# A change to a kernel

A Trainium2 kernel in Tile for eight cores. Each change is traced through the code before it is run; then its result is given, and at the end why.

## The inputs

From the reference program:

~~~python
kernel_name = 'mk_macaron_d2_jaxref_r8_78617c'
~~~

The reference program's inputs, by name, type and shape, before any split over the cores:

~~~text
L0_attn_x: bfloat16 [8, 512, 128]
L0_attn_Wq: bfloat16 [128, 128]
L0_attn_bq: bfloat16 [128]
L0_attn_Wk: bfloat16 [128, 128]
L0_attn_bk: bfloat16 [128]
L0_attn_Wv: bfloat16 [128, 128]
L0_attn_bv: bfloat16 [128]
L0_attn_Wo: bfloat16 [128, 128]
L0_attn_bo: bfloat16 [128]
L0_ffn_W1: bfloat16 [8, 128, 512]
L0_ffn_b1: bfloat16 [8, 512]
L0_ffn_W2: bfloat16 [8, 512, 128]
L0_ffn_b2: bfloat16 [8, 128]
L0_ffn_Wr: bfloat16 [128, 8]
L0_ffn_br: bfloat16 [8]
L1_attn_Wq: bfloat16 [128, 128]
L1_attn_Wk: bfloat16 [128, 128]
L1_attn_Wv: bfloat16 [128, 128]
L1_attn_Wo: bfloat16 [128, 128]
L1_ffn_router_w: bfloat16 [16, 128]
L1_ffn_router_b: bfloat16 [16]
L1_ffn_w1: bfloat16 [16, 128, 512]
L1_ffn_b1: bfloat16 [16, 512]
L1_ffn_w2: bfloat16 [16, 512, 128]
L1_ffn_b2: bfloat16 [16, 128]
~~~

## The kernel

This version passes the check below.

~~~python
import numpy as np
import concourse.bass as bass
from concourse import mybir
BF = mybir.dt.bfloat16
F32 = mybir.dt.float32
F16 = mybir.dt.float16
ACT = mybir.ActivationFunctionType
ALU = mybir.AluOpType
PSUM = bass.MemoryType.PSUM
AX = mybir.AxisListType
def input_shard_spec():
    return {"L0_attn_x": (("core_a", "core_b", "hbm"), None, None)}
def _consts():
    import ml_dtypes
    bf = ml_dtypes.bfloat16
    p = np.arange(128)
    c = {}
    c["identf"] = np.eye(128, dtype=np.float32)
    c["identb"] = np.eye(128).astype(bf)
    rot = np.zeros((128, 128), np.float32)
    for o in range(128):
        if o % 8 < 4:
            rot[o + 4, o] = -1.0
        else:
            rot[o - 4, o] = 1.0
    c["rot"] = rot.astype(bf)
    c["upper"] = (p[:, None] < p[None, :]).astype(bf)
    c["center"] = (np.eye(128) - 1.0 / 128).astype(bf)
    c["ones"] = np.ones((128, 128), bf)
    drop = np.eye(128, dtype=np.float32)
    drop[0, :] = -1.0
    drop[0, 0] = 0.0
    c["drop"] = drop.astype(bf)
    c["hmask"] = (p[:, None] // 8 == p[None, :] // 8).astype(np.float32)
    c["hmask16"] = (p[:, None] // 8 == np.arange(16)[None, :]).astype(np.float32)
    inv = 1.0 / 10000.0 ** (np.arange(0, 8, 2, dtype=np.float32) / np.float32(8))
    pos = (np.arange(2)[:, None, None] * 256 + np.arange(128)[None, None, :] * 2 + np.arange(2)[None, :, None]).reshape(-1).astype(np.float32)
    fr = pos[None, :] * inv[p % 4][:, None].astype(np.float32)
    c["cos"] = np.cos(fr).astype(np.float32)
    c["sin"] = np.sin(fr).astype(np.float32)
    c["before"] = np.broadcast_to(
        (np.arange(8)[None, :] < np.arange(8)[:, None]).astype(np.float32)[None], (128, 8, 8)
    ).copy()
    return c
def kernel(tc, ins, outs):
    nc = tc.nc
    out = outs[0]
    with (
        tc.tile_pool(name="const", bufs=1) as cp,
        tc.tile_pool(name="work", bufs=2) as wp,
        tc.tile_pool(name="h", bufs=5) as hp,
        tc.tile_pool(name="raw", bufs=1) as rp,
        tc.tile_pool(name="psA", bufs=2, space=PSUM) as psA,
        tc.tile_pool(name="psY", bufs=2, space=PSUM) as psY,
        tc.tile_pool(name="psB", bufs=2, space=PSUM) as psB,
    ):
        pid = nc.partition_id(engines=[mybir.EngineType.DVE])
        x = [cp.tile([128, 2, 128], F32, name=f"x{h}") for h in range(2)]
        xb = [cp.tile([128, 2, 128], BF, name=f"xb{h}") for h in range(2)]
        xin = ins["L0_attn_x"][0].rearrange("(h p i) d -> h p i d", h=2, i=2)
        nc.sync.dma_start(out=xb[0][:], in_=xin[0])
        nc.scalar.dma_start(out=xb[1][:], in_=xin[1])
        nc.scalar.preload_act_table(ACT.Gelu_apprx_tanh)
        K = {}
        for name, arr in _consts().items():
            h = nc.inline_tensor(arr, name="c_" + name)
            t = cp.tile(list(arr.shape), BF if arr.dtype != np.float32 else F32, name="k_" + name)
            K[name] = (t, h)
        def cload(eng, *names):
            for n in names:
                t, h = K[n]
                eng.dma_start(out=t[:], in_=h[:])
        def load(eng, shape, src, name, dt=BF):
            t = cp.tile(shape, dt, name=name)
            eng.dma_start(out=t[:], in_=src)
            return t
        def bcast_load(eng, ap1d, n, name):
            return load(eng, [128, n], ap1d.unsqueeze(0).broadcast_to([128, n]), name)
        cload(nc.scalar, "drop", "identf")
        b1s = {}
        b1s[0] = load(nc.scalar, [1, 8, 512], ins["L0_ffn_b1"].rearrange("(o e) f -> o e f", o=1), "b1s0")
        Wr0b = load(nc.gpsimd, [128, 8], ins["L0_ffn_Wr"][:, :], "Wr0b")
        Wr0r = bcast_load(nc.gpsimd, ins["L0_ffn_Wr"][0, :], 8, "Wr0r")
        br0 = load(nc.gpsimd, [1, 8], ins["L0_ffn_br"].rearrange("(o e) -> o e", o=1), "br0")
        b20 = load(nc.scalar, [8, 128], ins["L0_ffn_b2"][:, :], "b20")
        W1r, W1, W2 = {}, {}, {}
        for l, E in ((0, 8), (1, 16)):
            W1r[l] = [cp.tile([128, 2, 512], BF, name=f"W1r_{l}_{e}", tag=f"W1r_{e}") for e in range(E // 2)]
            W1[l] = [cp.tile([128, 4, 128], F16, name=f"W1_{l}_{e}") for e in range(E)]
            W2[l] = [cp.tile([128, 2, 4, 128], BF, name=f"W2_{l}_{e}") for e in range(E // 2)]
        def load_ffn(l, E, w1, w2):
            for e in range(E // 2):
                nc.sync.dma_start(out=W1r[l][e][:], in_=w1[2 * e : 2 * e + 2].rearrange("e d f -> d e f"))
                nc.sync.dma_start(
                    out=W2[l][e][:], in_=w2[2 * e : 2 * e + 2].rearrange("e (p c) d -> p e c d", c=4)
                )
        load_ffn(0, 8, ins["L0_ffn_W1"], ins["L0_ffn_W2"])
        cload(nc.sync, "identb", "rot", "ones")
        aw = {}
        def load_attn(l):
            for n in "kqvo":
                aw[l + n] = load(nc.sync, [128, 128], ins[f"{l}_attn_W{n}"][:, :], f"{l}W{n}n")
        load_attn("L0")
        bqk = cp.tile([128, 2], BF, name="bqk")
        nc.sync.dma_start(out=bqk[:, 0:1], in_=ins["L0_attn_bq"][:].rearrange("(p o) -> p o", o=1))
        nc.sync.dma_start(out=bqk[:, 1:2], in_=ins["L0_attn_bk"][:].rearrange("(p o) -> p o", o=1))
        cload(nc.sync, "cos", "sin", "hmask16")
        bv = bcast_load(nc.sync, ins["L0_attn_bv"][:], 128, "bv")
        bo = bcast_load(nc.sync, ins["L0_attn_bo"][:], 128, "bo")
        Wr1n = load(nc.sync, [16, 128], ins["L1_ffn_router_w"][:, :], "Wr1n")
        br1 = load(nc.sync, [1, 16], ins["L1_ffn_router_b"].rearrange("(o e) -> o e", o=1), "br1")
        b1s[1] = load(nc.sync, [1, 16, 512], ins["L1_ffn_b1"].rearrange("(o e) f -> o e f", o=1), "b1s1")
        b21 = load(nc.sync, [16, 128], ins["L1_ffn_b2"][:, :], "b21")
        load_ffn(1, 16, ins["L1_ffn_w1"], ins["L1_ffn_w2"])
        load_attn("L1")
        cload(nc.sync, "center", "hmask", "upper", "before")
        identf, identb = K["identf"][0], K["identb"][0]
        hm, hm16, ones, rot = K["hmask"][0], K["hmask16"][0], K["ones"][0], K["rot"][0]
        upper, before = K["upper"][0], K["before"][0]
        neghalf = cp.tile([128, 2], F32, name="neghalf")
        nc.gpsimd.memset(neghalf[:], -0.5)
        dummy = cp.tile([128, 128], BF, name="dummy")
        nc.vector.memset(dummy[:], 0.0)
        Wr0 = cp.tile([128, 8], F32, name="Wr0")
        Wr1 = cp.tile([128, 16], F32, name="Wr1")
        bcol = cp.tile([128, 4], F32, name="bcol")
        bf_sel = cp.tile([128, 8], F32, name="bf_sel")
        vaug = [cp.tile([128, 2, 16, 9], BF, name=f"vaug{h}") for h in range(2)]
        qr = [cp.tile([128, 256], F16, name=f"qr{h}") for h in range(2)]
        kr = [cp.tile([128, 256], F16, name=f"kr{h}") for h in range(2)]
        kms = [cp.tile([128, 16, 256], F16, name=f"kms{h}") for h in range(2)]
        def mm(o, l, r, start, stop):
            nc.tensor.matmul(o, lhsT=l, rhs=r, start=start, stop=stop, skip_group_check=True)
        def warm(n):
            wt = psA.tile([128, 4, 256], F32, name="warm", tag="up")
            for j in range(n):
                mm(wt[:, j % 4, 0:128], dummy[:], dummy[:], True, True)
        def big(shape, name):
            return psB.tile(shape, F32, name=name, tag="ps")
        def prep_w1(l, e, on_act=False):
            ps = big([128, 512], "w1ps")
            mm(ps[:], K["drop"][0][:], W1r[l][e // 2][:, e % 2, :], True, True)
            o, i = W1[l][e][:].rearrange("d c p -> d p c"), ps[:].rearrange("d (p c) -> d p c", c=4)
            if on_act:
                nc.scalar.copy(out=o, in_=i)
            else:
                nc.vector.tensor_copy(out=o, in_=i)
            nc.gpsimd.tensor_copy(
                out=W1[l][e][0:1], in_=b1s[l][:, e, :].rearrange("o (p c) -> o c p", c=4)
            )
        def stats(src, h):
            st = wp.tile([128, 2, 6], F32, name="st")
            mv = wp.tile([128, 2, 2], F32, name="mv")
            for i in range(2):
                nc.vector.bn_stats(out=st[:, i, :], in_=src[h][:, i, :])
            for i in range(2):
                nc.vector.bn_aggr(out=mv[:, i, :], in_=st[:, i, :])
            rstd = wp.tile([128, 2], F32, name="rstd", bufs=4)
            ve = wp.tile([128, 2], F32, name="ve", bufs=4)
            nc.vector.tensor_scalar_add(ve[:], mv[:, :, 1], 1e-5)
            nc.gpsimd.tensor_tensor(out=rstd[:], in0=ve[:], in1=neghalf[:], op=ALU.pow)
            return mv, rstd
        def ln(h, drop, res, src=None, slack=1):
            src = src or x
            mv, rstd = stats(src, h)
            yield
            xn = wp.tile([128, 2, 128], F32, name="xn")
            for i in range(2):
                nc.vector.tensor_scalar(
                    out=xn[:, i, :], in0=src[h][:, i, :], scalar1=mv[:, i, 0:1], scalar2=rstd[:, i : i + 1],
                    op0=ALU.subtract, op1=ALU.mult,
                )
            if drop:
                nc.vector.memset(xn[:, :, 0:1], 1.0)
            for _ in range(1 + slack):
                yield
            ps = psB.tile([128, 256], F32, name="xnps", tag="ps")
            for i in range(2):
                nc.tensor.transpose(ps[:, i * 128 : (i + 1) * 128], xn[:, i, :], identf[:])
            xnT = wp.tile([128, 256], F16, name="xnT", bufs=4)
            nc.vector.tensor_copy(out=xnT[:], in_=ps[:])
            if drop:
                xnTf = wp.tile([128, 256], F32, name="xnTf", bufs=4)
                nc.vector.tensor_copy(out=xnTf[:], in_=ps[:])
                res["xnTf"] = xnTf
            res["xnT"] = xnT
            yield
        def new_pair(E):
            mask = wp.tile([128, 2, 2, E], F32, name=f"mask{E}")
            g = wp.tile([128, 2, 2, E], F32, name=f"g{E}")
            return {"mask": mask, "g": g}
        def route(Wr, E, res, pair=None, h=0):
            yield
            lp = psB.tile([128, 2, E], F32, name="lp", tag="ps")
            for i in range(2):
                mm(lp[:, i, :], res["xnTf"][:, i * 128 : (i + 1) * 128], Wr[:], True, True)
            m8 = wp.tile([128, 2, 8], F32, name="m8")
            for i in range(2):
                nc.vector.max(out=m8[:, i, :], in_=lp[:, i, :])
            s = wp.tile([128, 2], F32, name="msum")
            nc.vector.tensor_add(s[:], m8[:, :, 0], m8[:, :, 1])
            z = wp.tile([128, 2, E], F32, name=f"z{E}")
            nc.vector.scalar_tensor_tensor(
                out=z[:], in0=s[:].unsqueeze(2).broadcast_to([128, 2, E]), scalar=-0.5, in1=lp[:],
                op0=ALU.mult, op1=ALU.add,
            )
            if pair is None:
                pair = new_pair(E)
            mask, g = pair["mask"][:, h], pair["g"][:, h]
            nc.vector.tensor_tensor(out=mask, in0=lp[:], in1=m8[:, :, 1:2].broadcast_to([128, 2, E]), op=ALU.is_ge)
            if E == 16:
                rs = wp.tile([128, 16], BF, name="rs", bufs=4)
                nc.vector.tensor_add(rs[:], mask[:, 0], mask[:, 1])
                res["rs"] = rs
            yield
            th = wp.tile([128, 2, E], F32, name=f"th{E}")
            nc.scalar.activation(th[:], z[:], ACT.Tanh)
            yield
            hfac = 0.25 if E == 8 else 0.5
            nc.vector.scalar_tensor_tensor(out=g, in0=th[:], scalar=1.0, in1=mask, op0=ALU.add, op1=ALU.mult)
            nc.vector.tensor_scalar(out=g, in0=g, scalar1=hfac, scalar2=None, op0=ALU.mult)
            res["g"] = g
        def add_b2(h, E, res, b2):
            g = res["gate"]
            gp = psB.tile([E, 2, 128], F32, name="gp", tag="ps")
            for i in range(2):
                nc.tensor.transpose(gp[:, i, :], g[:, i, :], identf[:])
            gT = wp.tile([E, 2, 128], BF, name=f"gT{E}")
            nc.vector.tensor_copy(out=gT[:], in_=gp[:])
            yield
            yield
            bp = psB.tile([128, 2, 128], F32, name="bp", tag="ps")
            for i in range(2):
                mm(bp[:, i, :], gT[:, i, :], b2[:], i == 0, True)
            nc.vector.tensor_add(x[h][:], x[h][:], bp[:])
            res["left"] -= 1
            yield
        side = []
        def step():
            for gen in list(side):
                try:
                    next(gen)
                except StopIteration:
                    side.remove(gen)
        def ensure(cond):
            n = 0
            while not cond():
                step()
                n += 1
                assert n < 200
        def seq(*gens):
            for gen in gens:
                yield from gen
        def lazy(f):
            yield from f()
        def until(cond):
            while not cond():
                yield
        def done(res):
            return lambda: res.get("left", 1) == 0
        def wait(n):
            for _ in range(n):
                yield
        def run(gen):
            for _ in gen:
                pass
        pend = []
        LAG = 2
        def job(up, down):
            pend.append((down, up()))
            if len(pend) > LAG:
                d, a = pend.pop(0)
                d(a)
            step()
        def flush():
            while pend:
                d, a = pend.pop(0)
                d(a)
                step()
        def late_accs(h, res):
            ys = res["ys"]
            yield from until(lambda: "gate" in res)
            if not ys:
                return
            xp = wp.tile([128, 2, 128], F32, name="xp")
            first = True
            for e in sorted(ys):
                yr = ys[e]
                gs = res["gate"][:, :, e : e + 1].broadcast_to([128, 2, 128])
                if first:
                    nc.gpsimd.tensor_tensor(out=xp[:], in0=yr[:], in1=gs, op=ALU.mult)
                else:
                    nc.gpsimd.tensor_tensor(out=yr[:], in0=yr[:], in1=gs, op=ALU.mult)
                    nc.gpsimd.tensor_tensor(out=xp[:], in0=xp[:], in1=yr[:], op=ALU.add)
                first = False
                yield
            yield
            yield
            nc.vector.tensor_add(x[h][:], x[h][:], xp[:])
            res["left"] -= len(ys)
        def ffn_jobs(l, E, h, res, func, before=None):
            ys = res["ys"] = {}
            res["left"] = E + 1
            side.append(late_accs(h, res))
            def mk(e):
                def up():
                    ps = psA.tile([128, 4, 256], F32, name="up", tag="up")
                    for c in range(4):
                        mm(ps[:, c, :], W1[l][e][:, c, :], res["xnT"][:], True, True)
                    hT = hp.tile([128, 4, 256], F16, name="hT")
                    nc.scalar.activation(hT[:], ps[:], func)
                    if before:
                        before(e)
                    return hT
                def down(hT):
                    y = psY.tile([128, 2, 128], F32, name="y", tag="y")
                    for c in range(4):
                        for i in range(2):
                            mm(
                                y[:, i, :], hT[:, c, i * 128 : (i + 1) * 128], W2[l][e // 2][:, e % 2, c, :],
                                c == 0 and i == 0, c == 3,
                            )
                    if "gate" not in res:
                        yr = rp.tile([128, 2, 128], F32, name=f"yr{e}")
                        nc.vector.tensor_copy(out=yr[:], in_=y[:])
                        ys[e] = yr
                    else:
                        for i in range(2):
                            nc.vector.scalar_tensor_tensor(
                                out=x[h][:, i, :], in0=y[:, i, :], scalar=res["gate"][:, i, e : e + 1],
                                in1=x[h][:, i, :], op0=ALU.mult, op1=ALU.add,
                            )
                        res["left"] -= 1
                return up, down
            for e in range(E):
                job(*mk(e))
        def ffn0_gate(h, res):
            yield from route(Wr0, 8, res)
            res["gate"] = res["g"]
            yield
            yield
            yield from until(lambda: "left" in res)
            yield from add_b2(h, 8, res, b20)
        GT = ACT.Gelu_apprx_tanh
        WT = {}
        def transpose_w(src, name, rhs=None, center=False):
            ps = psB.tile([128, 128], F32, name="wps", tag="ps")
            mm(ps[:], src[:], (rhs or identb)[:], True, True)
            t = cp.tile([128, 128], BF, name=name)
            nc.vector.tensor_copy(out=t[:], in_=ps[:])
            WT[name] = t
        def attn_weights():
            bps = psB.tile([128, 4], F32, name="bps", tag="ps")
            mm(bps[:, 0:2], rot[:], bqk[:], True, True)
            nc.vector.tensor_copy(out=bcol[:, 0:2], in_=bqk[:])
            nc.vector.tensor_copy(out=bcol[:, 2:4], in_=bps[:, 0:2])
            yield
            for n in "kqvo":
                transpose_w(aw["L0" + n], "L0" + n)
                yield
                if n in "qk":
                    transpose_w(aw["L0" + n], "L0r" + n, rot)
                    yield
        kqv = cp.tile([128, 384], BF, name="kqv")
        def l1_weights():
            transpose_w(aw["L1o"], "L1o")
            yield
            for j, n in enumerate("kqv"):
                transpose_w(aw["L1" + n], "L1" + n)
                yield
                yield
                cps = psB.tile([128, 128], F32, name="cwps", tag="ps")
                mm(cps[:], K["center"][0][:], WT["L1" + n][:], True, True)
                nc.vector.tensor_copy(out=kqv[:, j * 128 : (j + 1) * 128], in_=cps[:])
                yield
        def l1_router():
            wr1p = psB.tile([128, 16], BF, name="wr1p", tag="ps")
            nc.tensor.transpose(wr1p[:], Wr1n[:], identb[:16, :16])
            Wr1T = cp.tile([128, 16], BF, name="Wr1T")
            nc.vector.tensor_copy(out=Wr1T[:], in_=wr1p[:])
            yield
            yield
            wr1q = psB.tile([128, 16], F32, name="wr1q", tag="ps")
            mm(wr1q[:], K["drop"][0][:], Wr1T[:], True, True)
            nc.vector.tensor_copy(out=Wr1[:], in_=wr1q[:])
            nc.vector.tensor_copy(out=Wr1[0:1, :], in_=br1[:])
            nc.vector.tensor_copy(out=bf_sel[:], in_=before[:, bass.ds(pid, 1), :].rearrange("p a r -> p (a r)"))
            yield
        def rope(h, n, res):
            xnT = res["xnT"]
            hs = slice(h * 256, (h + 1) * 256)
            jj = "qk".index(n)
            pa = big([128, 2, 256], "pa")
            mm(pa[:, 0, :], WT["L0" + n][:], xnT[:], True, True)
            mm(pa[:, 1, :], WT["L0r" + n][:], xnT[:], True, True)
            ta = wp.tile([128, 256], F32, name="ta")
            tb = wp.tile([128, 256], F32, name="tb")
            nc.vector.scalar_tensor_tensor(
                out=ta[:], in0=pa[:, 0, :], scalar=bcol[:, jj : jj + 1], in1=K["cos"][0][:, hs],
                op0=ALU.add, op1=ALU.mult,
            )
            nc.vector.scalar_tensor_tensor(
                out=tb[:], in0=pa[:, 1, :], scalar=bcol[:, 2 + jj : 3 + jj], in1=K["sin"][0][:, hs],
                op0=ALU.add, op1=ALU.mult,
            )
            nc.vector.tensor_add((qr if n == "q" else kr)[h][:], ta[:], tb[:])
        def attn_v(h, res):
            vp = psB.tile([128, 2, 128], F32, name="vp", tag="ps")
            for i in range(2):
                mm(vp[:, i, :], res["xnT"][:, i * 128 : (i + 1) * 128], WT["L0v"][:], True, True)
            for i in range(2):
                nc.vector.tensor_tensor(
                    out=vaug[h][:, i, :, 0:8], in0=vp[:, i, :].rearrange("p (h d) -> p h d", d=8),
                    in1=bv[:].rearrange("p (h d) -> p h d", d=8), op=ALU.add,
                )
        def attn_prep(h, res):
            yield from ln(h, False, res)
            rope(h, "k", res)
            if h == 0:
                rope(h, "q", res)
                yield
                mask_keys(h, 2)
                attn_v(h, res)
                res["prep"] = True
                yield
            else:
                yield
                mask_keys(h, 4)
                attn_v(h, res)
                res["prep"] = True
                yield
                yield
                yield
                rope(h, "q", res)
                yield
        scale = float(1.0 / np.sqrt(np.float32(8.0)))
        def add_proj(h, oT, W):
            pp = psB.tile([128, 2, 128], F32, name="pp", tag="ps")
            for i in range(2):
                mm(pp[:, i, :], oT[:, i * 128 : (i + 1) * 128], W, True, True)
            nc.vector.tensor_add(x[h][:], x[h][:], pp[:])
        def flip(o, name, copy):
            oTp = psB.tile([128, 256], BF, name="oTp", tag="ps")
            for i in range(2):
                nc.tensor.transpose(oTp[:, i * 128 : (i + 1) * 128], o[:, i, :], identb[:])
            oT = wp.tile([128, 256], BF, name="oT")
            copy(oT[:], oTp[:])
            return oT
        def vcopy(o, i):
            nc.vector.tensor_copy(out=o, in_=i)
        def scopy(o, i):
            nc.scalar.copy(out=o, in_=i)
        avs = {}
        avleft = [16, 16]
        masked = [0, 0]
        def mask_keys(h, upto):
            while masked[h] < min(upto, 16):
                hd = masked[h]
                nc.vector.tensor_scalar_mul(kms[h][:, hd, :], kr[h][:], hm16[:, hd : hd + 1])
                masked[h] += 1
        def attn_jobs(h, kh):
            def mk(b):
                def up():
                    if kh == 0 and b == 0:
                        av_new = psY.tile([128, 2, 16, 9], F32, name="av", tag="y")
                        avs[h] = av_new
                    mask_keys(kh, 2 * b + 4 + min(b, 4))
                    sp = psA.tile([128, 2, 2, 256], F32, name="sp", tag="up")
                    for u in range(2):
                        for c in range(2):
                            mm(
                                sp[:, u, c, :], kms[kh][:, 2 * b + u, c * 128 : (c + 1) * 128], qr[h][:], True, True
                            )
                    pT = hp.tile([128, 2, 2, 256], BF, name="pT", tag="hT")
                    nc.scalar.activation(pT[:], sp[:], ACT.Exp, scale=scale)
                    return pT
                def down(pT):
                    av = avs[h]
                    for u in range(2):
                        for c in range(2):
                            for i in range(2):
                                mm(
                                    av[:, i, 2 * b + u, :], pT[:, u, c, i * 128 : (i + 1) * 128],
                                    vaug[kh][:, c, 2 * b + u, :],
                                    kh == 0 and b == 0 and u == 0 and c == 0 and i == 0, kh == 1 and c == 1,
                                )
                    avleft[h] -= 1
                return up, down
            for b in range(8):
                job(*mk(b))
        def attn_out(h, slack=0):
            yield from until(lambda: avleft[h] == 0)
            av = avs[h]
            o = wp.tile([128, 2, 128], BF, name="o")
            rec = wp.tile([128, 2, 16], F32, name="rec")
            nc.vector.reciprocal(rec[:], av[:, :, :, 8])
            for i in range(2):
                nc.vector.tensor_tensor(
                    out=o[:, i, :].rearrange("p (h d) -> p h d", d=8), in0=av[:, i, :, 0:8],
                    in1=rec[:, i, :].unsqueeze(2).broadcast_to([128, 16, 8]), op=ALU.mult,
                )
            nc.vector.tensor_tensor(
                out=x[h][:], in0=x[h][:], in1=bo[:].unsqueeze(1).broadcast_to([128, 2, 128]), op=ALU.add
            )
            for _ in range(1 + slack):
                yield
            oT = flip(o, "oT", vcopy)
            for _ in range(1 + slack):
                yield
            add_proj(h, oT, WT["L0o"][:])
        def ffn1_gates(ra, rb, pair):
            E = 16
            yield from until(lambda: "rs" in ra and "rs" in rb)
            yield
            yield
            cps = psB.tile([128, 3, E], F32, name="cps", tag="ps")
            mm(cps[:, 0, :], ones[:], ra["rs"][:], True, False)
            mm(cps[:, 0, :], ones[:], rb["rs"][:], False, True)
            mm(cps[:, 1, :], upper[:], ra["rs"][:], True, True)
            mm(cps[:, 2, :], ones[:], ra["rs"][:], True, False)
            mm(cps[:, 2, :], upper[:], rb["rs"][:], False, True)
            mine = wp.tile([128, 3, E], F32, name="mine")
            nc.vector.tensor_copy(out=mine[:], in_=cps[:])
            every = wp.tile([128, 8, E], F32, name="every")
            with tc.collective(replica_groups=[list(range(8))], shared_outs=[every[:]], sems=1) as cc:
                (recv,) = cc.sems
                cc.remote_dma_broadcast_einops(every[:], mine[:, 0, :], remote_sem=recv, repeat="R p f -> S p R f")
                cc.wait_inc(recv, 16, acquire=[every[:]])
            yield
            yield
            yield
            ev2 = wp.tile([128, 8, E], F32, name="ev2")
            nc.vector.tensor_tensor(
                out=ev2[:], in0=every[:], in1=bf_sel[:].unsqueeze(2).broadcast_to([128, 8, E]), op=ALU.mult
            )
            base = wp.tile([128, E], F32, name="base")
            nc.vector.tensor_reduce(out=base[:], in_=ev2[:].rearrange("p r e -> p e r"), axis=AX.X, op=ALU.add)
            pos = wp.tile([128, 2, 2, E], F32, name="pos")
            nc.vector.tensor_tensor(
                out=pos[:, :, 0, :], in0=mine[:, 1:3, :], in1=base[:].unsqueeze(1).broadcast_to([128, 2, E]), op=ALU.add
            )
            nc.vector.tensor_add(pos[:, :, 1, :], pos[:, :, 0, :], pair["mask"][:, :, 0, :])
            yield from until(lambda: "g" in ra and "g" in rb)
            gk = wp.tile([128, 2, 2, E], F32, name="gk")
            nc.vector.scalar_tensor_tensor(
                out=gk[:], in0=pos[:], scalar=640.0, in1=pair["g"][:], op0=ALU.is_lt, op1=ALU.mult
            )
            den = wp.tile([128, 4], F32, name="den")
            nc.vector.tensor_reduce(out=den[:], in_=gk[:].rearrange("p h i e -> p (h i) e"), axis=AX.X, op=ALU.add)
            nc.vector.tensor_scalar(out=den[:], in0=den[:], scalar1=1e-9, scalar2=2.0, op0=ALU.add, op1=ALU.mult)
            rd = wp.tile([128, 4], F32, name="rd")
            nc.vector.reciprocal(rd[:], den[:])
            nc.vector.tensor_tensor(
                out=gk[:].rearrange("p h i e -> p (h i) e"), in0=gk[:].rearrange("p h i e -> p (h i) e"),
                in1=rd[:].unsqueeze(2).broadcast_to([128, 4, E]), op=ALU.mult,
            )
            ra["gate"] = gk[:, 0]
            rb["gate"] = gk[:, 1]
            yield
            yield
            yield
            for h, r in enumerate((ra, rb)):
                yield from until(lambda: "left" in r)
                yield from add_b2(h, E, r, b21)
        kq = [cp.tile([128, 2, 256], BF, name=f"kq{h}") for h in range(2)]
        mx = [cp.tile([128, 2, 256], F32, name=f"mx{h}") for h in range(2)]
        ex = [cp.tile([128, 2, 256], F32, name=f"ex{h}") for h in range(2)]
        v1 = [cp.tile([128, 2, 128], BF, name=f"v1_{h}") for h in range(2)]
        def lin_flip(h, copy):
            ps = psB.tile([128, 256], F32, name="xps", tag="ps")
            for i in range(2):
                nc.tensor.transpose(ps[:, i * 128 : (i + 1) * 128], x[h][:, i, :], identf[:])
            xT = wp.tile([128, 256], F16, name="xT")
            copy(xT[:], ps[:])
            return xT
        def lin_early(h):
            yield
            yield
            mv, rstd = stats(x, h)
            xT = lin_flip(h, vcopy)
            yield
            yield
            for i in range(2):
                ps = big([128, 384], "kqvp")
                mm(ps[:], xT[:, i * 128 : (i + 1) * 128], kqv[:], True, True)
                r = rstd[:, i : i + 1]
                nc.vector.tensor_scalar(
                    out=ex[h][:, i, :], in0=ps[:, 0:256], scalar1=0.0, scalar2=r, op0=ALU.min, op1=ALU.mult
                )
                nc.vector.tensor_scalar(
                    out=mx[h][:, i, :], in0=ps[:, 0:256], scalar1=0.0, scalar2=r, op0=ALU.max, op1=ALU.mult
                )
                nc.vector.tensor_scalar(out=v1[h][:, i, :], in0=ps[:, 256:384], scalar1=r, scalar2=None, op0=ALU.mult)
                yield
        def lin_attention(r1A, r1B, pair):
            h = 1
            nc.scalar.preload_act_table(ACT.Exp)
            xT = lin_flip(h, scopy)
            mv, rstd = stats(x, h)
            nc.scalar.activation(ex[0][:], ex[0][:], ACT.Exp)
            ps = psA.tile([128, 2, 512], F32, name="kqvq", tag="up")
            for i in range(2):
                mm(ps[:, i, 0:384], xT[:, i * 128 : (i + 1) * 128], kqv[:], True, True)
            nc.vector.tensor_add(kq[0][:], ex[0][:], mx[0][:])
            kv = psY.tile([128, 2, 128], F32, name="kv", tag="y")
            def kvacc(h):
                for i in range(2):
                    mm(kv[:, 0, :], v1[h][:, i, :], kq[h][:, i, 0:128], h == 0 and i == 0, h == 1 and i == 1)
                    mm(kv[:, 1, :], ones[:], kq[h][:, i, 0:128], False, h == 1 and i == 1)
            kvacc(0)
            warm(8)
            for i in range(2):
                r = rstd[:, i : i + 1]
                nc.scalar.activation(ex[h][:, i, :], ps[:, i, 0:256], ACT.Exp, scale=r)
                nc.vector.tensor_scalar(
                    out=mx[h][:, i, :], in0=ps[:, i, 0:256], scalar1=0.0, scalar2=r, op0=ALU.max, op1=ALU.mult
                )
            for i in range(2):
                nc.scalar.activation(v1[h][:, i, :], ps[:, i, 256:384], ACT.Copy, scale=rstd[:, i : i + 1])
            for i in range(2):
                nc.vector.scalar_tensor_tensor(
                    out=kq[h][:, i, :], in0=ex[h][:, i, :], scalar=1.0, in1=mx[h][:, i, :], op0=ALU.min, op1=ALU.add
                )
            kvacc(1)
            nc.scalar.preload_act_table(ACT.Gelu)
            kvm = wp.tile([128, 128], BF, name="kvm")
            nc.vector.tensor_tensor(out=kvm[:], in0=kv[:, 0, :], in1=hm[:], op=ALU.mult)
            kwp = psB.tile([128, 128], F32, name="kwp", tag="ps")
            mm(kwp[:], kvm[:], WT["L1o"][:], True, True)
            kw = wp.tile([128, 128], BF, name="kw")
            scopy(kw[:], kwp[:])
            warm(14)
            def norm(h):
                q = kq[h][:, :, 128:256]
                pr = wp.tile([128, 2, 128], F32, name="pr")
                nc.vector.tensor_tensor(
                    out=pr[:], in0=q, in1=kv[:, 1, :].unsqueeze(1).broadcast_to([128, 2, 128]), op=ALU.mult
                )
                dn = wp.tile([128, 2, 16], F32, name="dn")
                nc.vector.tensor_reduce(
                    out=dn[:], in_=pr[:].rearrange("p i (h d) -> p i h d", d=8), axis=AX.X, op=ALU.add
                )
                yield
                nc.vector.tensor_scalar_add(dn[:], dn[:], 1e-6)
                nc.vector.reciprocal(dn[:], dn[:])
                qn = wp.tile([128, 2, 128], BF, name="qn")
                nc.vector.tensor_tensor(
                    out=qn[:].rearrange("p i (h d) -> p i h d", d=8), in0=q.rearrange("p i (h d) -> p i h d", d=8),
                    in1=dn[:].unsqueeze(3).broadcast_to([128, 2, 16, 8]), op=ALU.mult,
                )
                yield qn
            nA = norm(0)
            next(nA)
            qA = flip(next(nA), "qnT", scopy)
            warm(5)
            nB = norm(1)
            next(nB)
            add_proj(0, qA, kw[:])
            lnA = ln(0, True, r1A)
            next(lnA)
            warm(20)
            nBq = next(nB)
            run(lnA)
            warm(5)
            def rest():
                qB = flip(nBq, "qnT", scopy)
                yield
                add_proj(1, qB, kw[:])
                yield from ln(1, True, r1B)
                yield from route(Wr1, 16, r1B, pair, 1)
            side.append(rest())
            side.append(seq(wait(1), route(Wr1, 16, r1A, pair, 0)))
            side.append(ffn1_gates(r1A, r1B, pair))
        outv = out.rearrange("b (h p i) d -> h p b (i d)", h=2, i=2)
        def finish(h):
            xo = cp.tile([128, 256], BF, name=f"xo{h}")
            nc.vector.tensor_copy(out=xo[:], in_=x[h][:].rearrange("p i d -> p (i d)"))
            allx = cp.tile([128, 8, 256], BF, name=f"allx{h}")
            with tc.collective(replica_groups=[list(range(8))], shared_outs=[allx[:]], sems=1) as cc:
                (recv,) = cc.sems
                cc.remote_dma_broadcast_einops(allx[:], xo[:], remote_sem=recv, repeat="R p f -> S p R f")
                cc.wait_inc(recv, 16, acquire=[allx[:]])
            nc.sync.dma_start(out=outv[h], in_=allx[:])
            yield
        def w1_side(es):
            for e in es:
                prep_w1(1, e)
                yield
                if e % 2:
                    yield
        ET = mybir.EngineType
        with tc.manual_schedule(engines={ET.PE, ET.Activation, ET.DVE, ET.Pool}):
            rA, rB = {}, {}
            warm(34)
            run(ln(0, True, rA, xb))
            for h in range(2):
                nc.gpsimd.tensor_copy(out=x[h][:], in_=xb[h][:])
            for h in range(2):
                nc.gpsimd.memset(vaug[h][:], 1.0)
            warm(10)
            prep_w1(0, 0, True)
            warm(14)
            nc.vector.tensor_sub(Wr0[:], Wr0b[:], Wr0r[:])
            nc.vector.tensor_copy(out=Wr0[0:1, :], in_=br0[:])
            prep_w1(0, 1)
            side.append(seq(ffn0_gate(0, rA)))
            side.append(seq(ln(1, True, rB, xb), ffn0_gate(1, rB)))
            def before_up(e):
                if e + 2 < 8:
                    prep_w1(0, e + 2, e % 2 == 1)
            ffn_jobs(0, 8, 0, rA, GT, before=before_up)
            aA, aB = {}, {}
            side.append(attn_weights())
            side.append(seq(until(done(rA)), attn_prep(0, aA)))
            ffn_jobs(0, 8, 1, rB, GT)
            nc.scalar.preload_act_table(ACT.Exp)
            ensure(lambda: "prep" in aA)
            side.append(seq(until(done(rB)), attn_prep(1, aB)))
            attn_jobs(0, 0)
            ensure(lambda: "prep" in aB)
            side.append(seq(w1_side(range(0, 16)), l1_router()))
            attn_jobs(0, 1)
            rA, rB = {}, {}
            side.append(seq(attn_out(0, 1), ln(0, True, rA, slack=2), ffn0_gate(0, rA)))
            attn_jobs(1, 0)
            attn_jobs(1, 1)
            side.append(seq(attn_out(1), ln(1, True, rB), ffn0_gate(1, rB)))
            ensure(lambda: "xnT" in rA)
            ffn_jobs(0, 8, 0, rA, GT)
            ensure(lambda: "xnT" in rB)
            r1A, r1B = {}, {}
            pair = new_pair(16)
            side.append(seq(until(done(rA)), ln(0, True, r1A, slack=2), route(Wr1, 16, r1A, pair, 0)))
            ffn_jobs(0, 8, 1, rB, GT)
            side.append(seq(until(done(rB)), ln(1, True, r1B), route(Wr1, 16, r1B, pair, 1)))
            side.append(ffn1_gates(r1A, r1B, pair))
            ensure(lambda: "xnT" in r1A)
            side.append(l1_weights())
            ffn_jobs(1, 16, 0, r1A, ACT.Gelu)
            ensure(lambda: "xnT" in r1B)
            side.append(seq(until(done(r1A)), lin_early(0)))
            ffn_jobs(1, 16, 1, r1B, ACT.Gelu)
            flush()
            ensure(lambda: not side)
            q1A, q1B = {}, {}
            lin_attention(q1A, q1B, new_pair(16))
            ffn_jobs(1, 16, 0, q1A, ACT.Gelu)
            ensure(lambda: "xnT" in q1B)
            side.append(seq(until(done(q1A)), finish(0)))
            ffn_jobs(1, 16, 1, q1B, ACT.Gelu)
            flush()
            ensure(lambda: not side)
            run(finish(1))
~~~

## The check

Each version is built for the chip and then run in the instruction-level simulator with its race detector on. The run must end, and the outputs must be finite and agree with the reference within bounds. A version can fail by a data race, a semaphore race, a deadlock, NaN or inf, wrong values, a read of memory that it has not written, or a refusal by the build. The simulator fills memory that was never written with NaN and refuses most reads of bytes that still belong to an earlier tile. Tile gives a tile its slot at its first write; tiles of one tag take their slots in the order in which the code first writes them, while other ready work may be reordered; a deadlock over slots is found when the kernel is built.

## Change 1, to the kernel above

~~~diff
--- before.py
+++ after.py
@@ -430,9 +430,9 @@
                 res["prep"] = True
                 yield
                 yield
-                yield
                 rope(h, "q", res)
                 yield
+                yield from score_bound()
         scale = float(1.0 / np.sqrt(np.float32(8.0)))
         def add_proj(h, oT, W):
             pp = psB.tile([128, 2, 128], F32, name="pp", tag="ps")
@@ -450,6 +450,8 @@
             nc.vector.tensor_copy(out=o, in_=i)
         def scopy(o, i):
             nc.scalar.copy(out=o, in_=i)
+        shift = cp.tile([128, 1], F32, name="shift")
+        nc.vector.memset(shift[:], -6.0)
         avs = {}
         avleft = [16, 16]
         masked = [0, 0]
@@ -472,7 +474,7 @@
                                 sp[:, u, c, :], kms[kh][:, 2 * b + u, c * 128 : (c + 1) * 128], qr[h][:], True, True
                             )
                     pT = hp.tile([128, 2, 2, 256], BF, name="pT", tag="hT")
-                    nc.scalar.activation(pT[:], sp[:], ACT.Exp, scale=scale)
+                    nc.scalar.activation(pT[:], sp[:], ACT.Exp, scale=scale, bias=shift[:])
                     return pT
                 def down(pT):
                     av = avs[h]
@@ -488,6 +490,67 @@
                 return up, down
             for b in range(8):
                 job(*mk(b))
+        LIMIT = 48672.0
+        oslow = cp.tile([128, 2, 2, 128], BF, name="oslow")
+        hmb = cp.tile([128, 16], BF, name="hmb")
+        flag = cp.tile([128, 1], mybir.dt.int32, name="flag")
+        def score_bound():
+            nc.gpsimd.memset(oslow[:], 0.0)
+            nc.gpsimd.tensor_copy(out=hmb[:], in_=hm16[:])
+            peak = wp.tile([16, 2], F32, name="peak")
+            for j, r in enumerate((kr, qr)):
+                sq = wp.tile([128, 2, 256], BF, name="sq")
+                for h in range(2):
+                    nc.gpsimd.tensor_tensor(out=sq[:, h, :], in0=r[h][:], in1=r[h][:], op=ALU.mult)
+                yield
+                yield
+                ps = psB.tile([16, 512], F32, name="sqp", tag="ps")
+                mm(ps[:], hmb[:], sq[:].rearrange("p h t -> p (h t)"), True, True)
+                nc.vector.tensor_reduce(out=peak[:, j : j + 1], in_=ps[:], axis=AX.X, op=ALU.max)
+                yield
+            safe = wp.tile([16, 1], BF, name="safe")
+            prod = wp.tile([16, 1], F32, name="prod")
+            nc.vector.tensor_tensor(out=prod[:], in0=peak[:, 0:1], in1=peak[:, 1:2], op=ALU.mult)
+            nc.vector.tensor_scalar(out=safe[:], in0=prod[:], scalar1=LIMIT, scalar2=None, op0=ALU.is_le)
+            yield
+            cnt = psB.tile([128, 1], F32, name="cnt", tag="ps")
+            mm(cnt[:], ones[0:16, :], safe[:], True, True)
+            nc.vector.tensor_scalar(out=flag[:], in0=cnt[:], scalar1=15.5, scalar2=None, op0=ALU.is_lt)
+            flags["ready"] = True
+            yield
+        flags = {}
+        def exact_attention():
+            for h in range(2):
+                for hd in range(16):
+                    sp = psA.tile([128, 2, 512], F32, name="ssp", tag="up")
+                    for i in range(2):
+                        for kh in range(2):
+                            mm(
+                                sp[:, i, kh * 256 : (kh + 1) * 256], qr[h][:, i * 128 : (i + 1) * 128],
+                                kms[kh][:, hd, :], True, True,
+                            )
+                    nm = wp.tile([128, 2], F32, name="nm")
+                    nc.vector.tensor_reduce(out=nm[:], in_=sp[:], axis=AX.X, op=ALU.max)
+                    nc.vector.tensor_scalar(out=nm[:], in0=nm[:], scalar1=-scale, scalar2=None, op0=ALU.mult)
+                    pe = hp.tile([128, 2, 512], BF, name="pe", tag="hT")
+                    for i in range(2):
+                        nc.scalar.activation(pe[:, i, :], sp[:, i, :], ACT.Exp, scale=scale, bias=nm[:, i : i + 1])
+                    pp = psB.tile([128, 8, 128], BF, name="pep", tag="ps")
+                    for j in range(8):
+                        nc.tensor.transpose(pp[:, j, :], pe[:, j // 4, (j % 4) * 128 : (j % 4 + 1) * 128], identb[:])
+                    pT = hp.tile([128, 8, 128], BF, name="peT", tag="hT")
+                    nc.vector.tensor_copy(out=pT[:], in_=pp[:])
+                    ov = psB.tile([128, 2, 9], F32, name="ov", tag="ps")
+                    for j in range(8):
+                        mm(
+                            ov[:, j // 4, :], pT[:, j, :], vaug[j % 4 // 2][:, j % 2, hd, :], j % 4 == 0, j % 4 == 3
+                        )
+                    rc = wp.tile([128, 2], F32, name="rc")
+                    nc.vector.reciprocal(rc[:], ov[:, :, 8])
+                    nc.vector.tensor_tensor(
+                        out=oslow[:, h, :, hd * 8 : hd * 8 + 8], in0=ov[:, :, 0:8],
+                        in1=rc[:].unsqueeze(2).broadcast_to([128, 2, 8]), op=ALU.mult,
+                    )
         def attn_out(h, slack=0):
             yield from until(lambda: avleft[h] == 0)
             av = avs[h]
@@ -499,6 +562,9 @@
                     out=o[:, i, :].rearrange("p (h d) -> p h d", d=8), in0=av[:, i, :, 0:8],
                     in1=rec[:, i, :].unsqueeze(2).broadcast_to([128, 16, 8]), op=ALU.mult,
                 )
+            nc.vector.copy_predicated(
+                out=o[:], mask=flag[:].unsqueeze(2).broadcast_to([128, 2, 128]), data=oslow[:, h]
+            )
             nc.vector.tensor_tensor(
                 out=x[h][:], in0=x[h][:], in1=bo[:].unsqueeze(1).broadcast_to([128, 2, 128]), op=ALU.add
             )
@@ -721,6 +787,11 @@
             side.append(seq(w1_side(range(0, 16)), l1_router()))
             attn_jobs(0, 1)
             rA, rB = {}, {}
+            ensure(lambda: "ready" in flags)
+            mask_keys(1, 16)
+            unsafe = nc.values_load(flag[0:1, 0:1], engines=[ET.PE, ET.Activation, ET.DVE])
+            with tc.If(unsafe != 0):
+                exact_attention()
             side.append(seq(attn_out(0, 1), ln(0, True, rA, slack=2), ffn0_gate(0, rA)))
             attn_jobs(1, 0)
             attn_jobs(1, 1)
~~~

### Trace

1. Hunks in order.
 - `attn_prep`: one `yield` before the second `rope(h, "q", res)` goes; `yield from score_bound()` follows it.
 - `shift`: const [128,1] F32, DVE memset to -6.
 - `attn_jobs`: `Exp` gains `bias=shift[:]`.
 - New `oslow`, `hmb`, `flag` (const); `score_bound` uses tags `peak`, `sq`, `safe`, `prod` and psB tag `ps`; `exact_attention` uses psA `up`, hp `hT`, psB `ps`.
 - `attn_out`: `copy_predicated` into `o`.
 - Main body: `ensure`, `mask_keys(1, 16)`, `values_load` and a `tc.If` on PE, Activation and DVE.

2. The dropped `yield`. For h=1, `rope(1,"q")` now comes one step earlier. It reads `res["xnT"]`, written in `ln`, and `WT["L0q"]`, `WT["L0rq"]`, made by `attn_weights`, which half 0's q rope already needed. `qr[1]` is first read in `score_bound`, after the rope in program order. No reader moves ahead of its writer.

3. Names at run time. `score_bound`, `flags` and `LIMIT` are bound later in the kernel body than `attn_prep`, but the generator runs only in the scheduled block at the bottom, after all of them exist. `flag` and `oslow` are likewise bound before `attn_out` runs.

4. Shifted exponent. Every key of a row gets exp(s-6), in both halves and in the denominator column (column 8 of `vaug`, memset to 1.0). The factor exp(-6) cancels in `rec`. The bias is a [128,1] F32 operand, which ACTIVATE accepts. `shift` is written by DVE, read by ACT, and Tile supplies the wait.

5. `score_bound`, trip j=0 (`kr`). Pool squares `kr[0]` and `kr[1]` from SBUF into `sq` [128,2,256] BF; Pool touches no PSUM here. The matmul has lhsT `hmb` [128,16] and rhs [128,512], so K=128, M=16, N=512: output [16,512] F32 is 2048 bytes, exactly one bank. DVE reduces it to `peak[:,0:1]`. Trip j=1 (`qr`) fills `peak[:,1:2]`, and `sq` takes its second slot. Are all four inputs written? `kr[0]`, `qr[0]` come from `attn_prep(0)`, and `ensure(... "prep" in aA)` precedes half 1's generator; `kr[1]`, `qr[1]` come just before. Yes.

6. Count and flag. `safe` [16,1] BF is 1 where the product is at most 48672. `mm(cnt, ones[0:16,:], safe)` has K=16, M=128, N=1, both operands starting at partition 0. All safe gives 16, and 16 < 15.5 is 0; one unsafe head gives 15 and flag 1, equal on all 128 partitions. The threshold: sqrt(48672) = 220.6, times 0.3536 = 78; less 6, exponents lie in [-84, 72]. exp(72) is about 2e31 and exp(-84) about 3e-37, both normal in bf16 and F32. Neither overflow nor a zero denominator on the fast path.

7. Does any `ps` tile span a yield and starve the two psB slots? In `score_bound` each tile is written and consumed in one step. `prep_w1`, `l1_router` and `rope` do the same. No holder waits.

8. Is `ready` reached? After `prep`, half 1 needs about 3 steps, then `score_bound` takes 2+1 steps twice, then 2 more: about a dozen. `attn_jobs(0,1)` gives 8 and `ensure` the rest, far below 200. These steps also advance `w1_side`, which writes layer-1 `W1` tiles of its own. On Pool, `sq` is queued among the `prep_w1` bias copies in program order; those wait only on loaded `b1s` and on ACT or DVE copies that come earlier, so no cycle closes.

9. State at the `If`. With LAG = 2, two `pT` tiles of the last (0,1) jobs are pending, their `down` written after the block. They hold 2 of 5 `hT` slots. Inside, each trip asks for `pe` and `peT`. First trip: slots 3 and 4. Second trip: slot 5 and the one freed when the transposes have read the first `pe`. Trip 32: the same three circulate. Would a strict rotation ask for a pending slot? Slots come from a free pool, so the three suffice. `psA` had its `sp` tiles consumed by already written activations. `psY` keeps `av`, which the block does not allocate from. The slot count closes.

10. PSUM inside. `ssp` [128,2,512] F32 is 4096 bytes, two banks, same as `up`. Each of the four 256-column matmuls starts its own group; the Trainium skill's PSUM page says `first_mm` clears bits, not data, so the first half stays. `pep` [128,8,128] BF is 2048 bytes, one bank; transposes are bf16 to bf16 with even unit-step runs. `ov`: j=0..3 completes i=0 before j=4 starts i=1, so no open group is cleared. The open `av` group lives in a psY bank, untouched.

11. Indices inside. j=5: query chunk 1, keys 128..255 of half 0, `vaug[0][:,1,hd,:]`; j=7: `vaug[1][:,1,...]`. That matches the key layout kh*256 + c*128. `kms[0]` is fully masked by (0,0): at b=7 the bound is 14+4+4 = 22, clipped to 16; `kms[1]` by (0,1), so the explicit `mask_keys(1, 16)` adds nothing. Output lands in `oslow[:, h, :, hd*8:hd*8+8]`, shapes [128,2,8].

12. Block not taken: is `oslow` read unwritten? Pool memsets all 512 elements at the start of `score_bound`, so the predicated copy reads zeros and keeps `o`. Does any ordering rest on a wait in the skipped block? Even apart from Tile's own tracking, memset precedes `sq` on Pool, though Pool program order alone is no barrier between cores; Tile tracks the memset-to-copy dependency itself, and how it treats the branch is not printed.

13. Engines of the branch. The block issues only PE, ACT and DVE work, exactly the `values_load` list; no Pool or DMA instruction is inside. `flag` is written by DVE before the loads. Whether `If` works within `manual_schedule` is not printed.

14. `copy_predicated`: `o` BF [128,2,128], mask int32 [128,1] widened by zero steps to the same shape, data `oslow[:,h]` the same shape. All begin at partition 0, so no quadrant mismatch. Integer mask against bf16 data: the Trainium skill does not state a dtype rule for it.

15. Space: constants add about 1.1 KiB, `sq` 2 KiB, the rest is tiny.

16. Weighing. No certain fault was found. The riskiest new access is `copy_predicated` reading `oslow` across the branch, closed by `nc.gpsimd.memset(oslow[:], 0.0)`. The remaining doubts are a build complaint or deadlock from the conditional inside the manual schedule with pending `hT` tiles. The forecast is that it passes.

Verdict before the run: it passes the check (chance of passing: 70 in 100).

### Result

The version deadlocked.

~~~text
concourse.bass_interp.DeadlockException: Deadlock detected!
Tile pe_1204 (needed by I-1195, BassTileConditionalBlock from kernel.py::793) is waiting for a slot of tag 'hT' of pool 'h' (bufs=5); only 2 of that tag's slots are held (by pT_1147, pT_1169), but this control-flow block can't start until as many are free as its body uses.
If the tiles on a line above must be live at the same time, raise bufs= for their tag or give some of them another tag.
Core 0, ins I-2286, InstMatmult from kernel.py::133 deadlocked waiting for instruction I-1195, BassTileConditionalBlock from kernel.py::793 to start in instruction I-2286
Core 0, ins I-2286, InstMatmult from kernel.py::133 deadlocked waiting for instruction I-2251, InstMatmult from kernel.py::133 to start in instruction I-2286
Core 0, ins I-2287, InstMatmult from kernel.py::133 deadlocked waiting for instruction I-2286, InstMatmult from kernel.py::133 to start in instruction I-2287
Core 0, ins I-2289, InstMatmult from kernel.py::133 deadlocked waiting for instruction I-2286, InstMatmult from /op
~~~

## Trying a fix

Block I-1195 needs `hT` for `pe_1204` while `pT_1147` and `pT_1169` hold two of five slots. A block starts only when as many slots are free as its body uses; three are free, so the body likely uses more. With `LAG = 2`, `attn_jobs(0, 1)` leaves two `pT` tiles in `pend`; their `down` matmuls come after `with tc.If(unsafe != 0):`. Matmul I-2286, like them written after the block, waits for I-1195, which waits for their slots. The added `If` sets this off, and step 9's reuse of three slots fails. The message is cut after I-2289. A repair must write both `down` calls before the block. `flush()` does that without another buffer; a separate tag would cost space. No other conditional is printed.

~~~diff
--- before.py
+++ after.py
@@ -790,4 +790,5 @@
             ensure(lambda: "ready" in flags)
             mask_keys(1, 16)
+            flush()
             unsafe = nc.values_load(flag[0:1, 0:1], engines=[ET.PE, ET.Activation, ET.DVE])
             with tc.If(unsafe != 0):
~~~

Both pending `pT` tiles are read before the block, so all five `hT` slots can become free. The `up` tiles have their readers written, and each `ps` tile in a side step is consumed in that step, so those tags can also empty. `flush()` adds two side steps that only advance layer-1 preparation, and no space. A fault hidden behind the deadlock, in the register load, branch or predicated copy, remains the main risk; passing is more likely than not. Chance of passing: 77 in 100.

The patched version passed the check.

The run confirms that writing both pending `down` calls before the block ends the cycle; that the body needs more than three slots is the message's rule, and its exact figure stays unprinted. The patch cures the fault for the check and was not run on a chip. It gives up only the lag of two jobs across the block. The sentence that a repair must write both `down` calls before the block was too strict: the message also offers a separate tag.

## Why change 1 failed

The deciding rule comes from the message: a block waits until as many slots of a tag are free as its body uses. `exact_attention` takes 2 x 16 x 2 = 64 tiles from `hT`. Three free slots were not enough and the tag has five, so four or five must be free, likely five. Before the change `pT` shared `hT` with no block, so each tile needed only one free slot.

On a chip. The build stops while the instructions are being ordered, so no program exists and nothing reaches a chip.

The trace in hindsight. Step 9 found the right place but closed it with "Slots come from a free pool, so the three suffice". That took the body's tiles one at a time while the block runs. A conditional block is scheduled as one unit, so its slots must be free before it starts. Step 9 never compared the three free slots with what a body of 64 `hT` tiles reserves, nor asked what would free the other two.

Step 13 looked at the engines of the `If` and left its behaviour open without returning to the slots. Step 16 then named a "deadlock from the conditional inside the manual schedule with pending `hT` tiles" among the remaining doubts, yet let the verdict stand on step 9. The patched version passed, so no second fault that the check finds lay behind the deadlock.

To carry over. When a change adds, inside `tc.manual_schedule`, a `tc.If` body that allocates from a tag also used outside, count the slots held by tiles whose last readers are written after the block, and require the rest to cover as many tiles as the body uses, up to the tag's `bufs=`, before it starts.
